# Cross-attention kernel: three-term bf16 split of q and k moved to full-partition tiles, with a separate block-diagonal k layout and reordered waits around it

A Trainium2 kernel in raw Bass, reviewed for correctness before it was run.

## The reference

~~~python
import numpy as np
import jax
import jax.numpy as jnp
def _softmax(x, axis=-1):
    return jax.nn.softmax(x, axis=axis)
def _gelu(x):
    return jax.nn.gelu(x, approximate=True)
def _silu(x):
    return jax.nn.silu(x)
def _sigmoid(x):
    return jax.nn.sigmoid(x)
def _layernorm(x, axis=-1, eps=1e-05):
    m = jnp.mean(x, axis=axis, keepdims=True)
    v = jnp.var(x, axis=axis, keepdims=True)
    return (x - m) / jnp.sqrt(v + eps)
def _scatter_add(tgt, idx, src, axis=0):
    return tgt.at[idx].add(src)
def _segment_sum(src, seg, n):
    return jax.ops.segment_sum(src, seg, n)
kernel_name = 'mk_pixart_seq_d1_seqx_r8_85653b'
def setup_inputs(seed: int=0):
    np.random.seed(seed)
    _w = jnp.asarray
    def _rec_inputs():
        import jax
        import jax.numpy as jnp
        _rk = jax.random.key(seed)
        x = -0.0003929 + 0.9999 * jax.random.normal(jax.random.fold_in(_rk, 1), (128, 64, 128), jnp.float32)
        _lenS = 64 - jax.random.randint(jax.random.fold_in(_rk, 7), (128,), 0, max(1, 64 // 4) + 1, jnp.int32)
        _lenS2 = 64 - jax.random.randint(jax.random.fold_in(_rk, 8), (128,), 0, max(1, 64 // 4) + 1, jnp.int32)
        _ctx_1024P = jax.random.normal(jax.random.fold_in(_rk, 11), (128, 16, 128), jnp.float32)
        _ctx_1024c = jax.random.dirichlet(jax.random.fold_in(_rk, 511), 0.3 * jnp.ones((16,), jnp.float32), (128, 64))
        _ctx_1024t = jnp.einsum('bsk,bkd->bsd', _ctx_1024c, _ctx_1024P)
        _ctx_1024t = _ctx_1024t * jax.lax.rsqrt(jnp.mean(jnp.square(_ctx_1024t)) + 1e-12) * 0.953939
        ctx_1024 = -1.39393e-06 + 0.999914 * (_ctx_1024t + 0.3 * jax.random.normal(jax.random.fold_in(_rk, 611), (128, 64, 128), jnp.float32))
        cond_1024 = -0.00920427 + 1.00102 * jax.random.normal(jax.random.fold_in(_rk, 12), (128, 128), jnp.float32)
        return (x, ctx_1024, cond_1024)
    x, ctx_1024, cond_1024 = _rec_inputs()
    def _L0_xcond_setup():
        import jax, jax.numpy as jnp
        import numpy as np
        EPS = 1e-05
        def _ada_ln(x, c, W_ss, b_ss):
            mu = jnp.mean(x, axis=-1, keepdims=True)
            var = jnp.mean((x - mu) ** 2, axis=-1, keepdims=True)
            h = (x - mu) / jnp.sqrt(var + EPS)
            ss = jax.nn.silu(c) @ W_ss + b_ss
            scale, bias = jnp.split(ss, 2, axis=-1)
            return (1.0 + scale)[:, None, :] * h + bias[:, None, :]
        key = jax.random.key(seed)
        ks = jax.random.split(key, 12)
        B, Lq, Lkv, H = (8, 256, 64, 128)
        s = 0.02
        return {'x_q': jax.random.normal(ks[0], (B, Lq, H), jnp.float32), 'x_kv': jax.random.normal(ks[1], (B, Lkv, H), jnp.float32), 't_vec': jax.random.normal(ks[2], (B, H), jnp.float32), 'Wq': jax.random.normal(ks[3], (H, H), jnp.float32) * s, 'bq': jnp.zeros((H,), jnp.float32), 'Wkv': jax.random.normal(ks[4], (H, 2 * H), jnp.float32) * s, 'bkv': jnp.zeros((2 * H,), jnp.float32), 'Wp': jax.random.normal(ks[5], (H, H), jnp.float32) * s, 'bp': jnp.zeros((H,), jnp.float32), 'Wss_q': jax.random.normal(ks[6], (H, 2 * H), jnp.float32) * s, 'bss_q': jnp.zeros((2 * H,), jnp.float32), 'Wss_kv': jax.random.normal(ks[7], (H, 2 * H), jnp.float32) * s, 'bss_kv': jnp.zeros((2 * H,), jnp.float32)}
    _L0_xcond_all = _L0_xcond_setup()
    _L0_xcond_in = {k: v for k, v in _L0_xcond_all.items() if k in ('Wq', 'bq', 'Wkv', 'bkv', 'Wp', 'bp', 'Wss_q', 'bss_q', 'Wss_kv', 'bss_kv')}
    del _L0_xcond_all
    return {'x': x, 'ctx_1024': ctx_1024, 'cond_1024': cond_1024, 'L0_xcond_Wq': _L0_xcond_in['Wq'], 'L0_xcond_bq': _L0_xcond_in['bq'], 'L0_xcond_Wkv': _L0_xcond_in['Wkv'], 'L0_xcond_bkv': _L0_xcond_in['bkv'], 'L0_xcond_Wp': _L0_xcond_in['Wp'], 'L0_xcond_bp': _L0_xcond_in['bp'], 'L0_xcond_Wss_q': _L0_xcond_in['Wss_q'], 'L0_xcond_bss_q': _L0_xcond_in['bss_q'], 'L0_xcond_Wss_kv': _L0_xcond_in['Wss_kv'], 'L0_xcond_bss_kv': _L0_xcond_in['bss_kv']}
def reference(x, ctx_1024, cond_1024, L0_xcond_Wq, L0_xcond_bq, L0_xcond_Wkv, L0_xcond_bkv, L0_xcond_Wp, L0_xcond_bp, L0_xcond_Wss_q, L0_xcond_bss_q, L0_xcond_Wss_kv, L0_xcond_bss_kv):
    import jax
    import jax.numpy as jnp
    def _L0_xcond_ref(x_q, x_kv, t_vec, Wq, bq, Wkv, bkv, Wp, bp, Wss_q, bss_q, Wss_kv, bss_kv):
        import jax, jax.numpy as jnp
        import numpy as np
        EPS = 1e-05
        def _ada_ln(x, c, W_ss, b_ss):
            mu = jnp.mean(x, axis=-1, keepdims=True)
            var = jnp.mean((x - mu) ** 2, axis=-1, keepdims=True)
            h = (x - mu) / jnp.sqrt(var + EPS)
            ss = jax.nn.silu(c) @ W_ss + b_ss
            scale, bias = jnp.split(ss, 2, axis=-1)
            return (1.0 + scale)[:, None, :] * h + bias[:, None, :]
        B, Lq, H = x_q.shape
        Lkv = x_kv.shape[1]
        nh = 16
        dh = H // nh
        xq = _ada_ln(x_q, t_vec, Wss_q, bss_q)
        xkv = _ada_ln(x_kv, t_vec, Wss_kv, bss_kv)
        q = (xq @ Wq + bq).reshape(B, Lq, nh, dh)
        kv = (xkv @ Wkv + bkv).reshape(B, Lkv, 2, nh, dh)
        k = kv[:, :, 0]
        v = kv[:, :, 1]
        scores = jnp.einsum('bqhd,bkhd->bhqk', q, k) / jnp.sqrt(jnp.float32(dh))
        attn = jax.nn.softmax(scores, axis=-1)
        out = jnp.einsum('bhqk,bkhd->bqhd', attn, v).reshape(B, Lq, H)
        return x_q + (out @ Wp + bp)
    x = _L0_xcond_ref(x, ctx_1024, cond_1024, L0_xcond_Wq, L0_xcond_bq, L0_xcond_Wkv, L0_xcond_bkv, L0_xcond_Wp, L0_xcond_bp, L0_xcond_Wss_q, L0_xcond_bss_q, L0_xcond_Wss_kv, L0_xcond_bss_kv)
    return x
_drawn_inputs = setup_inputs
def setup_inputs(seed=0):
    import zlib
    import numpy as np
    out = dict(_drawn_inputs(seed))
    spreads = {'L0_xcond_bq': (0.0, 0.8),
     'L0_xcond_bkv': (0.0, 0.366),
     'L0_xcond_bp': (0.0, 0.1),
     'L0_xcond_bss_q': (0.0, 0.8),
     'L0_xcond_bss_kv': (0.0, 0.8)}
    factors = {'cond_1024': 7.614, 'L0_xcond_Wq': 8.0, 'L0_xcond_Wss_q': 8.0, 'L0_xcond_Wss_kv': 7.146}
    for name, (base, spread) in spreads.items():
        noise = np.random.default_rng([zlib.crc32(name.encode()), seed]).standard_normal(out[name].shape)
        drawn = base * np.exp(spread * noise) if base else spread * noise
        out[name] = jnp.asarray(drawn.astype(out[name].dtype))
    for name, factor in factors.items():
        out[name] = (out[name] * factor).astype(out[name].dtype)
    return out
~~~

## The kernel before

This version failed with a data race:

~~~text
RaceCondition: Serialization hazard (Pool instruction with Q7 core 4 reading SBUF partitions 64-79 then Pool instruction with Q7 core 0 reading SBUF partitions 64-79): the earlier instruction is Pool instruction #18 and engine Pool is only synchronized with Pool instructions through #17 when the current instruction issues; two Q7 cores both reading, or both writing, the same 16 SBUF partitions at the same time can corrupt data and hang the Pool engine (seen on trn2 hardware). Make the Pool engine wait for the earlier instruction's completion before it issues the current one.
Earlier instruction:
I-214 :  PL TensorTensor wait:S[q_hi]>=1 out=[dt.float32@qk_res_set:[[1024, 128], [1, 512]]] in=[dt.float32@qk_set:[[1024, 128], [1, 512]], dt.bfloat16@qparts_set:[[1536, 128], [1, 512]]] op=AluOpType.subtract  update:S[q_res]++1
Current instruction:
I-217 :  PL TensorTensor out=[dt.float32@qk_res_set+66048:[[1024, 64], [1, 512]]] in=[dt.float32@qk_set+66048:[[1024, 64], [1, 512]], dt.bfloat16@kparts_set+196672:[[3072, 64], [128, 8], [1, 64]]] op=AluOpType.subtract  update:S[k_res]++1
~~~

~~~python
import concourse.bass as bass
from concourse import mybir
from contextlib import ExitStack
def cross_attention_kernel(
    nc: bass.Bass,
    x: bass.AP,
    ctx_in: bass.AP,
    cond: bass.AP,
    Wq: bass.AP,
    bq: bass.AP,
    Wkv: bass.AP,
    bkv: bass.AP,
    Wp: bass.AP,
    bp: bass.AP,
    Wss_q: bass.AP,
    bss_q: bass.AP,
    Wss_kv: bass.AP,
    bss_kv: bass.AP,
    out: bass.AP,
):
    fp32 = mybir.dt.float32
    bf16 = mybir.dt.bfloat16
    ALU = mybir.AluOpType
    ACT = mybir.ActivationFunctionType
    AX = mybir.AxisListType
    B, L, H = x.shape
    NH = 16
    DH = H // NH
    EPS = 1e-5
    SCALE = float(DH) ** -0.5
    P = 128
    HP = NH // 2
    R = 2 * DH
    NP = 4
    GB = 2 * NP
    COLS = GB * L
    GROUPS = B // GB
    Q_TERMS = [0, 0, 0, 1, 1, 2]
    K_TERMS = [0, 1, 2, 0, 1, 0]
    TERMS = len(Q_TERMS)
    SROWS = TERMS * R
    AROWS = SROWS + 4
    NEWTON = 3
    MAGIC = 0x5F3759DF
    VC = 32
    x_g = x.rearrange("(g n b) s h -> g (b s) n h", n=NP, b=2)
    c_g = ctx_in.rearrange("(g n b) s h -> g (b s) n h", n=NP, b=2)
    o_g = out.rearrange("(g n b) s h -> g (b s) n h", n=NP, b=2)
    ctx = ExitStack()
    with ctx:
        def sb(name, shape, dt=fp32):
            return ctx.enter_context(nc.sbuf_tensor(name, shape, dt))
        def sem(name):
            return ctx.enter_context(nc.semaphore(name))
        wq = sb("wq", [P, H])
        wkv = sb("wkv", [P, 2 * H])
        wp = sb("wp", [P, H])
        wq_r = sb("wq_r", [P, H])
        wk_r = sb("wk_r", [P, H])
        wss = sb("wss", [P, 2, 2 * H])
        row_bss = sb("row_bss", [1, 2, 2 * H])
        row_bq = sb("row_bq", [1, H])
        row_bkv = sb("row_bkv", [1, 2 * H])
        row_bq_r = sb("row_bq_r", [1, H])
        row_bk_r = sb("row_bk_r", [1, H])
        bp_all = sb("bp_all", [P, H])
        ones_row = sb("ones_row", [1, P])
        ident = sb("ident", [P, P])
        ident_b = sb("ident_b", [P, P], bf16)
        head_ones = sb("head_ones", [2 * 64, GB, 2, L], bf16)
        cnd = sb("cnd", [P, H])
        sig = sb("sig", [P, H])
        sil = sb("sil", [P, H])
        silT = sb("silT", [P, B])
        ada = sb("ada", [P, 4, B])
        fb = sb("fb", [P, 3, B])
        X = sb("X", [P, 2, NP, H])
        C = sb("C", [P, 2, NP, H])
        XB = sb("XB", [P, 2, NP, H])
        bstat = sb("bstat", [P, 2 * NP, 6])
        meanvar = sb("meanvar", [P, 2 * NP, 2])
        rstd = sb("rstd", [P, 2 * NP])
        var_eps = sb("var_eps", [P, 2 * NP])
        newton = sb("newton", [P, 2, 2 * NP])
        XN = sb("XN", [P, 2 * NP, H])
        xT = sb("xT", [P, COLS])
        cT = sb("cT", [P, COLS])
        qk = sb("qk", [P, 2, COLS])
        qk_res = sb("qk_res", [P, 2, COLS])
        qparts = sb("qparts", [P, 3, COLS], bf16)
        kparts = sb("kparts", [P, 3, GB, 2, L], bf16)
        QS = [sb(f"QS{i}", [P, HP, COLS], bf16) for i in range(2)]
        KS = [sb(f"KS{i}", [P, HP, GB, 2 * L], bf16) for i in range(2)]
        VB = [sb(f"VB{i}", [P, GB, HP, VC]) for i in range(2)]
        nmax = sb("nmax", [P, 2, HP, NP])
        nmax_b = sb("nmax_b", [P, 2, 2 * HP * NP], bf16)
        nmaxT = sb("nmaxT", [P, P], bf16)
        E = sb("E", [P, 2, COLS])
        U = sb("U", [P, 2, COLS])
        rden = sb("rden", [P, 2, NP * 4, 2])
        ON = sb("ON", [P, NP, 2, 4, 2, DH])
        OT = sb("OT", [P, COLS])
        Y = sb("Y", [P, NP, H])
        def bank(name):
            return ctx.enter_context(nc.psum_tensor(name, [P, 512], fp32))
        S_ps = [bank("S0"), bank("S1")]
        T_ps = [bank("T0"), bank("T1")]
        O_ps = [bank("O0"), bank("O1")]
        M_ps = [bank("M0"), bank("M1")]
        w_in = sem("w_in")
        w_ready = sem("w_ready")
        cond_in = sem("cond_in")
        ident_zero = sem("ident_zero")
        ident_ready = sem("ident_ready")
        ones_ready = sem("ones_ready")
        zeros_ready = sem("zeros_ready")
        kones_in = sem("kones_in")
        cond_exp = sem("cond_exp")
        cond_dve = sem("cond_dve")
        silu_ready = sem("silu_ready")
        silT_done = sem("silT_done")
        silT_ready = sem("silT_ready")
        ada_done = sem("ada_done")
        ada_ready = sem("ada_ready")
        fb_done = sem("fb_done")
        fb_ready = sem("fb_ready")
        x_in, c_in, y_out, m_in = sem("x_in"), sem("c_in"), sem("y_out"), sem("m_in")
        q_in = [sem(f"q_in{i}") for i in range(3)]
        k_in = [sem(f"k_in{i}") for i in range(3)]
        bstat_ready, meanvar_ready = sem("bstat_ready"), sem("meanvar_ready")
        root = [sem(f"root{i}") for i in range(3 + 3 * NEWTON)]
        xn_ready, cn_ready, xb_ready = sem("xn_ready"), sem("cn_ready"), sem("xb_ready")
        s_done = [sem(f"s_done{j}") for j in range(HP)]
        max_done = [sem(f"max_done{j}") for j in range(HP)]
        nmax_hi, nmax_lo = sem("nmax_hi"), sem("nmax_lo")
        mT_done, mT_ready = sem("mT_done"), sem("mT_ready")
        xT_done, cT_done = sem("xT_done"), sem("cT_done")
        xT_ready, cT_ready = sem("xT_ready"), sem("cT_ready")
        q_done, k_done, v_done = sem("q_done"), sem("k_done"), sem("v_done")
        q_ready, k_ready, v_ready = sem("q_ready"), sem("k_ready"), sem("v_ready")
        hi_ready = [sem("q_hi"), sem("k_hi")]
        res_ready = [sem("q_res"), sem("k_res")]
        mid_ready = [sem("q_mid"), sem("k_mid")]
        lo_ready = [sem("q_lo"), sem("k_lo")]
        st_done = [sem(f"st_done{j}") for j in range(HP)]
        exp_done = [sem(f"exp_done{j}") for j in range(HP)]
        pv_done = [sem(f"pv_done{j}") for j in range(HP)]
        u_ready = [sem("u_ready0"), sem("u_ready1")]
        ut_done = [sem("ut_done0"), sem("ut_done1")]
        rden_ready = [sem("rden_ready0"), sem("rden_ready1")]
        on_ready = [sem("on_ready0"), sem("on_ready1")]
        ot_done, ot_ready, yp_done, y_ready = sem("ot_done"), sem("ot_ready"), sem("yp_done"), sem("y_ready")
        N_W = 10
        def steps(eng, step):
            step(-1, 1, tail=False, attn=False, prep=True, stats=True)
            step(0, 0, tail=False, attn=True, prep=True, stats=True)
            n = (GROUPS - 3) // 2 * 2
            with eng.Fori(1, 1 + n, 2) as t:
                step(t, 1, tail=True, attn=True, prep=True, stats=True)
                step(t + 1, 0, tail=True, attn=True, prep=True, stats=True)
            for t in range(1 + n, GROUPS + 1):
                step(t, t % 2, tail=True, attn=t < GROUPS, prep=t + 1 < GROUPS, stats=t + 2 < GROUPS)
        def by_batch(ap):
            return ap.rearrange("p (b s) -> p b s", b=GB)
        def per_batch(src, g):
            return src[:, bass.ds(g * GB, GB)].unsqueeze(2).to_broadcast([P, GB, L])
        block = ctx.enter_context(nc.Block())
        @block.sync
        def _(sp):
            sp.dma_start(cnd[:, :], cond).then_inc(cond_in, 16)
            sp.dma_start(wss[:, 0, :], Wss_q).then_inc(w_in, 16)
            sp.dma_start(wss[:, 1, :], Wss_kv).then_inc(w_in, 16)
            sp.dma_start(row_bss[:, 0, :], bss_q.unsqueeze(0)).then_inc(w_in, 16)
            sp.dma_start(row_bss[:, 1, :], bss_kv.unsqueeze(0)).then_inc(w_in, 16)
            sp.dma_start(X[:, 0], x_g[0]).then_inc(x_in, 16)
            sp.dma_start(C[:, 0], c_g[0]).then_inc(c_in, 16)
            sp.dma_start(wq[:, :], Wq).then_inc(w_in, 16)
            sp.dma_start(wkv[:, :], Wkv).then_inc(w_in, 16)
            sp.dma_start(wp[:, :], Wp).then_inc(w_in, 16)
            sp.dma_start(row_bq[:, :], bq.unsqueeze(0)).then_inc(w_in, 16)
            sp.dma_start(row_bkv[:, :], bkv.unsqueeze(0)).then_inc(w_in, 16)
            sp.dma_start(bp_all[:, :], bp.partition_broadcast(P)).then_inc(w_in, 16)
            sp.wait_ge(ones_ready, 2)
            for i in range(2):
                for r in range(4):
                    sp.dma_start(KS[i][SROWS + r:SROWS + r + 1, :, :, :],
                                 head_ones[64 * (r % 2):64 * (r % 2) + HP, :, :, :]).then_inc(kones_in, 16)
            def step(t, par, tail, attn, prep, stats):
                if stats:
                    if not isinstance(t, int) or t >= 0:
                        sp.wait_ge(xb_ready, t + 1)
                    sp.dma_start(X[:, par], x_g[t + 2]).then_inc(x_in, 16)
                    sp.dma_start(C[:, par], c_g[t + 2]).then_inc(c_in, 16)
                if prep:
                    dst = KS[1 - par]
                    if tail:
                        sp.wait_ge(st_done[HP - 1], t)
                    for part, ready in ((0, hi_ready), (1, mid_ready), (2, lo_ready)):
                        if part == 1 and tail:
                            sp.wait_ge(y_ready, t)
                            sp.dma_start(o_g[t - 1], Y[:, :, :]).then_inc(y_out, 16)
                        sp.wait_ge(ready[1], t + 2)
                        for term in range(TERMS):
                            if K_TERMS[term] != part:
                                continue
                            sp.dma_start(dst[term * R:(term + 1) * R, :, :, :],
                                         kparts[:, part, :, :, :]).then_inc(k_in[part], 16)
                elif tail:
                    sp.wait_ge(y_ready, t)
                    sp.dma_start(o_g[t - 1], Y[:, :, :]).then_inc(y_out, 16)
            steps(sp, step)
            sp.wait_ge(y_out, 16 * GROUPS)
            sp.wait_ge(kones_in, 16 * 8)
        @block.gpsimd
        def _(pool):
            nc.gpsimd.memset(ident[:, :], 0.0).then_inc(ident_zero, 1)
            nc.gpsimd.memset(ident_b[:, :], 0.0).then_inc(ident_zero, 1)
            pool.wait_ge(ident_zero, 2)
            for m in (ident, ident_b):
                nc.gpsimd.affine_select(out=m[:, :], in_=m[:, :], compare_op=ALU.not_equal, fill=1.0, base=0,
                                        pattern=[[-1, P]], channel_multiplier=1).then_inc(ident_ready, 1)
            pool.wait_ge(w_in, 16 * N_W)
            def normalise_group(g, par):
                pool.wait_ge(x_in, 16)
                pool.wait_ge(root[-1], g + 1)
                if not isinstance(g, int) or g >= 1:
                    pool.wait_ge(xT_done, g)
                    pool.wait_ge(cT_done, g)
                for n in range(2 * NP):
                    src = (X if n < NP else C)[:, par, n % NP, :]
                    ins = nc.gpsimd.tensor_scalar(XN[:, n, :], src, meanvar[:, n, 0:1], rstd[:, n:n + 1],
                                                  ALU.subtract, ALU.mult)
                    if n == NP - 1:
                        ins.then_inc(xn_ready, 1)
                ins.then_inc(cn_ready, 1)
            normalise_group(0, 0)
            def step(t, par, tail, attn, prep, stats):
                if prep:
                    pool.wait_ge(hi_ready[0], t + 2)
                    nc.gpsimd.tensor_tensor(qk_res[:, 0, :], qk[:, 0, :], qparts[:, 0, :],
                                            ALU.subtract).then_inc(res_ready[0], 1)
                    pool.wait_ge(hi_ready[1], t + 2)
                    for h2 in range(2):
                        p = slice(64 * h2, 64 * h2 + 64)
                        ins = nc.gpsimd.tensor_tensor(by_batch(qk_res[p, 1, :]), by_batch(qk[p, 1, :]),
                                                      kparts[p, 0, :, h2, :], ALU.subtract)
                    ins.then_inc(res_ready[1], 1)
                    pool.wait_ge(mid_ready[0], t + 2)
                    if attn:
                        pool.wait_ge(q_in[2], 16 * Q_TERMS.count(2) * (t + 1))
                    nc.gpsimd.tensor_tensor(qparts[:, 2, :], qk_res[:, 0, :], qparts[:, 1, :],
                                            ALU.subtract).then_inc(lo_ready[0], 1)
                    pool.wait_ge(mid_ready[1], t + 2)
                    if attn:
                        pool.wait_ge(k_in[2], 16 * K_TERMS.count(2) * (t + 1))
                    for h2 in range(2):
                        p = slice(64 * h2, 64 * h2 + 64)
                        ins = nc.gpsimd.tensor_tensor(kparts[p, 2, :, h2, :], by_batch(qk_res[p, 1, :]),
                                                      kparts[p, 1, :, h2, :], ALU.subtract)
                    ins.then_inc(lo_ready[1], 1)
                    if tail:
                        pool.wait_ge(y_ready, t)
                    nc.gpsimd.tensor_tensor(XB[:, 1 - par], X[:, 1 - par],
                                            bp_all[:, :].unsqueeze(1).to_broadcast([P, NP, H]),
                                            ALU.add).then_inc(xb_ready, 1)
                if stats:
                    normalise_group(t + 2, par)
            steps(pool, step)
        @block.scalar
        def _(act):
            act.wait_ge(cond_in, 16)
            nc.scalar.activation(sig[:, :], cnd[:, :], ACT.Exp, scale=-1.0).then_inc(cond_exp, 1)
            def step(t, par, tail, attn, prep, stats):
                q_dst = QS[1 - par]
                def q_stack(part):
                    for term in range(TERMS):
                        if Q_TERMS[term] == part:
                            act.dma_start(q_dst[term * R:(term + 1) * R, :, :],
                                          qparts[:, part, :]).then_inc(q_in[part], 16)
                def first(i):
                    act.wait_ge((q_ready, k_ready)[i], t + 2)
                    if attn:
                        act.wait_ge(q_in[0] if i == 0 else k_in[0],
                                    16 * (Q_TERMS if i == 0 else K_TERMS).count(0) * (t + 1))
                    cut(i, 0, qk, hi_ready[i])
                def cut(i, part, src, ready):
                    if i == 0:
                        nc.scalar.activation(qparts[:, part, :], src[:, 0, :], ACT.Copy).then_inc(ready, 1)
                        return
                    for h2 in range(2):
                        p = slice(64 * h2, 64 * h2 + 64)
                        ins = nc.scalar.activation(kparts[p, part, :, h2, :], by_batch(src[p, 1, :]), ACT.Copy)
                    ins.then_inc(ready, 1)
                def exp(j):
                    act.wait_ge(st_done[j], t + 1)
                    if j >= 2:
                        act.wait_ge(pv_done[j - 2], t + 1)
                    elif tail:
                        act.wait_ge(pv_done[j + 6], t)
                    nc.scalar.activation(E[:, j % 2, :], T_ps[j % 2][:, :], ACT.Exp,
                                         scale=SCALE).then_inc(exp_done[j], 1)
                def unnormalised(half):
                    act.wait_ge(pv_done[4 * half + 3], t + 1)
                    if tail:
                        act.wait_ge(ut_done[half], t)
                    nc.scalar.activation(U[:, half, :], O_ps[half][:, :], ACT.Copy).then_inc(u_ready[half], 1)
                def middle(i):
                    act.wait_ge(res_ready[i], t + 2)
                    if attn:
                        act.wait_ge(q_in[1] if i == 0 else k_in[1],
                                    16 * (Q_TERMS if i == 0 else K_TERMS).count(1) * (t + 1))
                    cut(i, 1, qk_res, mid_ready[i])
                if attn:
                    act.wait_ge(mT_done, t + 1)
                    if tail:
                        act.wait_ge(m_in, 16 * t)
                    nc.scalar.activation(nmaxT[:, :], M_ps[0][:, 0:P // 2].bitcast(bf16),
                                         ACT.Copy).then_inc(mT_ready, 1)
                    act.wait_ge(mT_ready, t + 1)
                    act.dma_start(QS[par][SROWS:AROWS, :, :], nmaxT[:, :]).then_inc(m_in, 16)
                if prep:
                    if not attn:
                        act.wait_ge(zeros_ready, 1)
                    first(0)
                    first(1)
                    act.wait_ge(hi_ready[0], t + 2)
                    q_stack(0)
                    act.wait_ge(v_done, t + 2)
                    v_src = M_ps[1][:, :].rearrange("p (n hp h2 d) -> p n hp h2 d", n=NP, hp=HP, h2=2)
                    v_dst = VB[1 - par][:, :, :, :].rearrange("p (n b) hp c -> p n b hp c", b=2)
                    for b in range(2):
                        for h2 in range(2):
                            ins = nc.scalar.activation(
                                v_dst[64 * h2:64 * h2 + 64, :, b, :, h2 * DH:(h2 + 1) * DH],
                                v_src[64 * b:64 * b + 64, :, :, h2, :], ACT.Copy)
                    ins.then_inc(v_ready, 1)
                if attn:
                    exp(0)
                    exp(1)
                if prep:
                    middle(0)
                if attn:
                    exp(2)
                if prep:
                    middle(1)
                    act.wait_ge(mid_ready[0], t + 2)
                    q_stack(1)
                if attn:
                    exp(3)
                    exp(4)
                    unnormalised(0)
                    exp(5)
                    exp(6)
                if prep:
                    act.wait_ge(lo_ready[0], t + 2)
                    q_stack(2)
                if attn:
                    exp(7)
                    unnormalised(1)
            steps(act, step)
        @block.vector
        def _(dve):
            nc.vector.memset(ones_row[:, :], 1.0).then_inc(ones_ready, 1)
            nc.vector.memset(head_ones[:, :, :, :].bitcast(fp32), 0.0).then_inc(cond_dve, 1)
            for v in VB:
                nc.vector.memset(v[:, :, :, :], 0.0).then_inc(cond_dve, 1)
            dve.wait_ge(cond_dve, 3)
            nc.vector.memset(head_ones[0:HP, :, 0, :], 1.0)
            nc.vector.memset(head_ones[64:64 + HP, :, 1, :], 1.0).then_inc(ones_ready, 1)
            for v in VB:
                nc.vector.memset(v[0:64, :, :, R:R + 1], 1.0)
                nc.vector.memset(v[64:128, :, :, R + 1:R + 2], 1.0).then_inc(cond_dve, 1)
            dve.wait_ge(cond_dve, 5)
            nc.vector.memset(kparts[:, :, :, :, :].bitcast(fp32), 0.0).then_inc(zeros_ready, 1)
            dve.wait_ge(w_in, 16 * N_W)
            for dst, src in ((wq_r, wq[:, :]), (wk_r, wkv[:, 0:H]), (row_bq_r, row_bq[:, :]),
                             (row_bk_r, row_bkv[:, 0:H])):
                ins = nc.vector.tensor_copy(dst[:, :].rearrange("i (r hp) -> i r hp", r=R),
                                            src.rearrange("i (hp r) -> i r hp", r=R))
            ins.then_inc(w_ready, 1)
            dve.wait_ge(cond_exp, 1)
            nc.vector.tensor_scalar(sig[:, :], sig[:, :], 1.0, None, ALU.add).then_inc(cond_dve, 1)
            dve.wait_ge(cond_dve, 6)
            nc.vector.reciprocal(sig[:, :], sig[:, :]).then_inc(cond_dve, 1)
            dve.wait_ge(cond_dve, 7)
            nc.vector.tensor_tensor(sil[:, :], cnd[:, :], sig[:, :], ALU.mult).then_inc(silu_ready, 1)
            dve.wait_ge(silT_done, 1)
            nc.vector.tensor_copy(silT[:, :], M_ps[0][:, 0:B]).then_inc(silT_ready, 1)
            dve.wait_ge(ada_done, 1)
            a4 = M_ps[1][:, :].rearrange("p (a b) -> p a b", a=4)
            nc.vector.tensor_scalar(ada[:, 0:4:2, :], a4[:, 0:4:2, :], 1.0, None, ALU.add)
            nc.vector.tensor_copy(ada[:, 1:4:2, :], a4[:, 1:4:2, :]).then_inc(ada_ready, 1)
            dve.wait_ge(fb_done, 1)
            nc.vector.tensor_copy(fb[:, :, :], M_ps[0][:, 0:3 * B].rearrange("p (a b) -> p a b", a=3))\
                .then_inc(fb_ready, 1)
            dve.wait_ge(fb_ready, 1)
            dve.wait_ge(ada_ready, 1)
            def statistics(g, par):
                dve.wait_ge(x_in, 16 * (g + 1))
                dve.wait_ge(c_in, 16 * (g + 1))
                for n in range(2 * NP):
                    ins = nc.vector.bn_stats(bstat[:, n, :], (X if n < NP else C)[:, par, n % NP, :])
                ins.then_inc(bstat_ready, 1)
                dve.wait_ge(x_in, 16)
                if not isinstance(g, int) or g >= 1:
                    dve.wait_ge(cn_ready, g)
                dve.wait_ge(bstat_ready, g + 1)
                for n in range(2 * NP):
                    ins = nc.vector.bn_aggr(meanvar[:, n, :], bstat[:, n, :])
                ins.then_inc(meanvar_ready, 1)
                i32 = mybir.dt.int32
                dve.wait_ge(meanvar_ready, g + 1)
                nc.vector.tensor_scalar(var_eps[:, :], meanvar[:, :, 1], EPS, None, ALU.add).then_inc(root[0], 1)
                dve.wait_ge(root[0], g + 1)
                nc.vector.tensor_scalar(newton[:, 0, :].bitcast(i32), var_eps[:, :].bitcast(i32), 1, None,
                                        ALU.logical_shift_right).then_inc(root[1], 1)
                dve.wait_ge(root[1], g + 1)
                nc.vector.tensor_scalar(rstd[:, :].bitcast(i32), newton[:, 0, :].bitcast(i32), -1.0, float(MAGIC),
                                        ALU.mult, ALU.add).then_inc(root[2], 1)
                for i in range(NEWTON):
                    link = root[2 + 3 * i:6 + 3 * i]
                    dve.wait_ge(link[0], g + 1)
                    nc.vector.tensor_tensor(newton[:, 0, :], rstd[:, :], rstd[:, :], ALU.mult).then_inc(link[1], 1)
                    dve.wait_ge(link[1], g + 1)
                    nc.vector.scalar_tensor_tensor(newton[:, 1, :], newton[:, 0, :], -0.5, var_eps[:, :],
                                                   ALU.mult, ALU.mult).then_inc(link[2], 1)
                    dve.wait_ge(link[2], g + 1)
                    nc.vector.scalar_tensor_tensor(rstd[:, :], newton[:, 1, :], 1.5, rstd[:, :],
                                                   ALU.add, ALU.mult).then_inc(link[3], 1)
            statistics(0, 0)
            def step(t, par, tail, attn, prep, stats):
                def maximum(j):
                    dve.wait_ge(s_done[j], t + 1)
                    if j == 0 and tail:
                        dve.wait_ge(nmax_lo, t)
                    nc.vector.tensor_reduce(nmax[:, :, j, :].rearrange("p h n -> p n h"),
                                            S_ps[j % 2][:, :].rearrange("p (n h k) -> p n h k", n=NP, h=2),
                                            AX.X, ALU.max, negate=True).then_inc(max_done[j], 1)
                def divide(half):
                    src = M_ps[half][:, :].rearrange("p (n c) -> p n c", c=VC)
                    dve.wait_ge(ut_done[half], t)
                    nc.vector.reciprocal(rden[:, half], src[:, :, R:R + 2]).then_inc(rden_ready[half], 1)
                    dve.wait_ge(rden_ready[half], t)
                    if not isinstance(t, int) or t >= 2:
                        dve.wait_ge(ot_done, t - 1)
                    for h in range(2):
                        ins = nc.vector.tensor_tensor(
                            ON[:, :, half, :, h, :],
                            src[:, :, h * DH:(h + 1) * DH].rearrange("p (n j) d -> p n j d", n=NP),
                            rden[:, half, :, h].rearrange("p (n j) -> p n j", n=NP).unsqueeze(3)
                                .to_broadcast([P, NP, 4, DH]), ALU.mult)
                    ins.then_inc(on_ready[half], 1)
                def add_v_bias():
                    dve.wait_ge(ot_done, t)
                    if not isinstance(t, int) or t >= 2:
                        dve.wait_ge(yp_done, t - 1)
                    nc.vector.tensor_tensor(by_batch(OT[:, :]), by_batch(M_ps[0][:, :]),
                                            per_batch(fb[:, 2, :], t - 1), ALU.add).then_inc(ot_ready, 1)
                def add_x():
                    dve.wait_ge(yp_done, t)
                    dve.wait_ge(xb_ready, t)
                    if not isinstance(t, int) or t >= 2:
                        dve.wait_ge(y_out, 16 * (t - 1))
                    nc.vector.tensor_tensor(Y[:, :, :], M_ps[1][:, :].rearrange("p (n h) -> p n h", n=NP),
                                            XB[:, 1 - par], ALU.add).then_inc(y_ready, 1)
                if attn:
                    maximum(0)
                    maximum(1)
                if tail:
                    divide(0)
                if attn:
                    maximum(2)
                if tail:
                    divide(1)
                if attn:
                    maximum(3)
                    maximum(4)
                if tail:
                    add_v_bias()
                if attn:
                    maximum(5)
                    maximum(6)
                if tail:
                    add_x()
                if attn:
                    maximum(7)
                    dve.wait_ge(max_done[HP - 1], t + 1)
                    if tail:
                        dve.wait_ge(mT_done, t)
                    flat = nmax[:, :, :, :].rearrange("p h j n -> p (h j n)")
                    nc.vector.tensor_copy(nmax_b[:, 0, :], flat).then_inc(nmax_hi, 1)
                    dve.wait_ge(nmax_hi, t + 1)
                    nc.vector.tensor_tensor(nmax_b[:, 1, :], flat, nmax_b[:, 0, :],
                                            ALU.subtract).then_inc(nmax_lo, 1)
                if prep:
                    dve.wait_ge(xT_done, t + 2)
                    if attn:
                        dve.wait_ge(q_done, t + 1)
                    nc.vector.tensor_tensor(by_batch(xT[:, :]), by_batch(M_ps[0][:, :]),
                                            per_batch(ada[:, 0, :], t + 1), ALU.mult).then_inc(xT_ready, 1)
                    dve.wait_ge(cT_done, t + 2)
                    if attn:
                        dve.wait_ge(v_done, t + 1)
                    nc.vector.tensor_tensor(by_batch(cT[:, :]), by_batch(M_ps[1][:, :]),
                                            per_batch(ada[:, 2, :], t + 1), ALU.mult).then_inc(cT_ready, 1)
                    for i, done, ready, ps in ((0, q_done, q_ready, M_ps[1]), (1, k_done, k_ready, M_ps[0])):
                        dve.wait_ge(done, t + 2)
                        if attn:
                            dve.wait_ge(hi_ready[i], t + 1)
                            dve.wait_ge(res_ready[i], t + 1)
                        nc.vector.tensor_tensor(by_batch(qk[:, i, :]), by_batch(ps[:, :]),
                                                per_batch(fb[:, i, :], t + 1), ALU.add).then_inc(ready, 1)
                if stats:
                    statistics(t + 2, par)
            steps(dve, step)
        @block.tensor
        def _(pe):
            pe.wait_ge(ident_ready, 2)
            pe.wait_ge(silu_ready, 1)
            nc.tensor.transpose(M_ps[0][:, 0:B], sil[:, :], ident[:, :]).then_inc(silT_done, 1)
            pe.wait_ge(ones_ready, 1)
            pe.wait_ge(w_in, 16 * N_W)
            pe.wait_ge(silT_ready, 1)
            for a in range(4):
                dst = M_ps[1][:, a * B:(a + 1) * B]
                cols = slice(a % 2 * H, (a % 2 + 1) * H)
                nc.tensor.matmul(dst, wss[:, a // 2, cols], silT[:, :], start=True, stop=False)
                ins = nc.tensor.matmul(dst, row_bss[:, a // 2, cols], ones_row[:, :], start=False, stop=True)
            ins.then_inc(ada_done, 1)
            pe.wait_ge(ada_ready, 1)
            pe.wait_ge(w_ready, 1)
            for a, (w, row, src) in enumerate(((wq_r[:, :], row_bq_r[:, :], 1), (wk_r[:, :], row_bk_r[:, :], 3),
                                               (wkv[:, H:2 * H], row_bkv[:, H:2 * H], 3))):
                dst = M_ps[0][:, a * B:(a + 1) * B]
                nc.tensor.matmul(dst, w, ada[:, src, :], start=True, stop=False)
                ins = nc.tensor.matmul(dst, row, ones_row[:, :], start=False, stop=True)
            ins.then_inc(fb_done, 1)
            pe.wait_ge(fb_ready, 1)
            def step(t, par, tail, attn, prep, stats):
                def scores_q(j):
                    if j >= 2:
                        pe.wait_ge(max_done[j - 2], t + 1)
                    elif tail:
                        pe.wait_ge(max_done[j + 6], t)
                    for b in range(2):
                        for n in range(NP):
                            c = (2 * n + b) * L
                            ins = nc.tensor.matmul(
                                S_ps[j % 2][64 * b:64 * b + 64, n * 2 * L:(n + 1) * 2 * L],
                                QS[par][0:SROWS, j, c:c + L], KS[par][0:SROWS, j, 2 * n + b, :],
                                start=True, stop=True)
                    ins.then_inc(s_done[j], 1)
                def scores_k(j):
                    if j >= 2:
                        pe.wait_ge(exp_done[j - 2], t + 1)
                    elif tail:
                        pe.wait_ge(exp_done[j + 6], t)
                    for b in range(GB):
                        ins = nc.tensor.matmul(T_ps[j % 2][:, b * L:(b + 1) * L],
                                               KS[par][0:AROWS, j, b, :],
                                               QS[par][0:AROWS, j, b * L:(b + 1) * L], start=True, stop=True)
                    ins.then_inc(st_done[j], 1)
                def values(j):
                    pe.wait_ge(exp_done[j], t + 1)
                    if tail and j % 4 == 0:
                        pe.wait_ge(u_ready[j // 4], t)
                    r = 32 * (j % 4)
                    for b in range(GB):
                        ins = nc.tensor.matmul(O_ps[j // 4][r:r + VC, b * L:(b + 1) * L],
                                               VB[par][:, b, j, :], E[:, j % 2, b * L:(b + 1) * L],
                                               start=True, stop=True)
                    ins.then_inc(pv_done[j], 1)
                def outputs_back(half):
                    pe.wait_ge(u_ready[half], t)
                    if attn:
                        pe.wait_ge((k_ready, v_ready)[half], t + 1)
                    elif half == 0:
                        pe.wait_ge(mT_ready, t)
                    else:
                        pe.wait_ge(y_ready, t - 1)
                    for n in range(NP):
                        ins = nc.tensor.transpose(M_ps[half][:, n * P:(n + 1) * P],
                                                  U[:, half, n * P:(n + 1) * P], ident[:, :])
                    ins.then_inc(ut_done[half], 1)
                def outputs_feature():
                    pe.wait_ge(on_ready[0], t)
                    pe.wait_ge(on_ready[1], t)
                    for n in range(NP):
                        ins = nc.tensor.transpose(M_ps[0][:, n * P:(n + 1) * P], ON[:, n].rearrange("p a j h d -> p (a j h d)"), ident[:, :])
                    ins.then_inc(ot_done, 1)
                def project_out():
                    pe.wait_ge(ot_ready, t)
                    for n in range(NP):
                        ins = nc.tensor.matmul(M_ps[1][:, n * H:(n + 1) * H], OT[:, n * P:(n + 1) * P],
                                               wp[:, :], start=True, stop=True)
                    ins.then_inc(yp_done, 1)
                if attn:
                    for part in range(3):
                        pe.wait_ge(q_in[part], 16 * Q_TERMS.count(part) * (t + 1))
                        pe.wait_ge(k_in[part], 16 * K_TERMS.count(part) * (t + 1))
                    scores_q(0)
                    scores_q(1)
                if tail:
                    outputs_back(0)
                if attn:
                    scores_q(2)
                if tail:
                    outputs_back(1)
                if attn:
                    scores_q(3)
                    scores_q(4)
                if tail:
                    outputs_feature()
                if attn:
                    scores_q(5)
                    scores_q(6)
                if tail:
                    project_out()
                if attn:
                    scores_q(7)
                if prep:
                    for n0, normal, done, ps in ((0, xn_ready, xT_done, M_ps[0]), (NP, cn_ready, cT_done, M_ps[1])):
                        pe.wait_ge(normal, t + 2)
                        if tail:
                            pe.wait_ge(y_ready if n0 else ot_ready, t)
                        elif attn:
                            pe.wait_ge(v_ready if n0 else k_ready, t + 1)
                        for n in range(NP):
                            ins = nc.tensor.transpose(ps[:, n * P:(n + 1) * P], XN[:, n0 + n, :], ident[:, :])
                        ins.then_inc(done, 1)
                if attn:
                    pe.wait_ge(nmax_lo, t + 1)
                    if prep:
                        pe.wait_ge(xT_ready, t + 2)
                    elif tail:
                        pe.wait_ge(ot_ready, t)
                    nc.tensor.transpose(M_ps[0][:, 0:P // 2].bitcast(bf16),
                                        nmax_b[:, :, :].rearrange("p a c -> p (a c)"),
                                        ident_b[:, :]).then_inc(mT_done, 1)
                if prep:
                    pe.wait_ge(cT_ready, t + 2)
                    pe.wait_ge(xT_ready, t + 2)
                    nc.tensor.matmul(M_ps[1][:, :], wq_r[:, :], xT[:, :],
                                     start=True, stop=True).then_inc(q_done, 1)
                    if attn:
                        pe.wait_ge(mT_ready, t + 1)
                    nc.tensor.matmul(M_ps[0][:, :], wk_r[:, :], cT[:, :],
                                     start=True, stop=True).then_inc(k_done, 1)
                    pe.wait_ge(q_ready, t + 2)
                    for n in range(NP):
                        ins = nc.tensor.matmul(M_ps[1][:, n * H:(n + 1) * H], cT[:, n * P:(n + 1) * P],
                                               wkv[:, H:2 * H], start=True, stop=True)
                    ins.then_inc(v_done, 1)
                if attn:
                    pe.wait_ge(m_in, 16 * (t + 1))
                    if not tail:
                        pe.wait_ge(kones_in, 16 * 8)
                    pe.wait_ge(v_ready, t + 1)
                    scores_k(0)
                    scores_k(1)
                    for j in range(HP):
                        values(j)
                        if j + 2 < HP:
                            scores_k(j + 2)
            steps(pe, step)
_INS = ['x', 'ctx_1024', 'cond_1024', 'L0_xcond_Wq', 'L0_xcond_bq', 'L0_xcond_Wkv', 'L0_xcond_bkv', 'L0_xcond_Wp',
        'L0_xcond_bp', 'L0_xcond_Wss_q', 'L0_xcond_bss_q', 'L0_xcond_Wss_kv', 'L0_xcond_bss_kv']
_OUTS = [((128, 64, 128), 'float32')]
def kernel(**inputs):
    import numpy as _np
    import concourse.bacc as _bacc
    from concourse import mybir as _mybir
    from concourse.bass_utils import run_bass_kernel_spmd as _run
    nc = _bacc.Bacc("TRN2", target_bir_lowering=False, num_devices=1)
    arrays, args = {}, []
    for name in _INS:
        a = _np.ascontiguousarray(inputs[name])
        arrays[f"in_{name}_dram"] = a
        args.append(nc.dram_tensor(f"in_{name}_dram", a.shape, _mybir.dt.from_np(a.dtype), kind="ExternalInput").ap())
    for i, (shape, dtype) in enumerate(_OUTS):
        dt = _mybir.dt.from_np(_np.dtype(dtype))
        args.append(nc.dram_tensor(f"out_{i}_dram", shape, dt, kind="ExternalOutput").ap())
    cross_attention_kernel(nc, *args)
    r = _run(nc, [arrays], core_ids=[0])
    got = tuple(r.results[0][f"out_{i}_dram"] for i in range(len(_OUTS)))
    return got[0]
~~~

## The change

The change makes every GpSimd instruction of the split cover all 128 partitions, so that each Q7 core keeps its own 16 partitions from one instruction to the next. The high, middle and low bf16 parts of q and k now live in one dense tile `parts`. VectorE then copies each k part into `kspread`, a zeroed tile that holds the per-head block-diagonal layout which the DMAs stack into `KS`. GpSimd also waits for the next group's statistics before the `XB` add, so `xb_ready` carries that ordering to the sync engine's loads.

~~~diff
--- before.py
+++ after.py
@@ -86,10 +86,10 @@
         xT = sb("xT", [P, COLS])
         cT = sb("cT", [P, COLS])
         qk = sb("qk", [P, 2, COLS])
         qk_res = sb("qk_res", [P, 2, COLS])
-        qparts = sb("qparts", [P, 3, COLS], bf16)
-        kparts = sb("kparts", [P, 3, GB, 2, L], bf16)
+        parts = sb("parts", [P, 2, 3, COLS], bf16)
+        kspread = sb("kspread", [P, 3, GB, 2, L], bf16)
         QS = [sb(f"QS{i}", [P, HP, COLS], bf16) for i in range(2)]
         KS = [sb(f"KS{i}", [P, HP, GB, 2 * L], bf16) for i in range(2)]
         VB = [sb(f"VB{i}", [P, GB, HP, VC]) for i in range(2)]
         nmax = sb("nmax", [P, 2, HP, NP])
@@ -141,8 +141,9 @@
         hi_ready = [sem("q_hi"), sem("k_hi")]
         res_ready = [sem("q_res"), sem("k_res")]
         mid_ready = [sem("q_mid"), sem("k_mid")]
         lo_ready = [sem("q_lo"), sem("k_lo")]
+        kspread_ready = [sem(f"kspread_ready{i}") for i in range(3)]
         st_done = [sem(f"st_done{j}") for j in range(HP)]
         exp_done = [sem(f"exp_done{j}") for j in range(HP)]
         pv_done = [sem(f"pv_done{j}") for j in range(HP)]
         u_ready = [sem("u_ready0"), sem("u_ready1")]
@@ -163,8 +164,13 @@
         def by_batch(ap):
             return ap.rearrange("p (b s) -> p b s", b=GB)
         def per_batch(src, g):
             return src[:, bass.ds(g * GB, GB)].unsqueeze(2).to_broadcast([P, GB, L])
+        def used_up(eng, i, part, t):
+            if i == 0:
+                eng.wait_ge(q_in[part], 16 * Q_TERMS.count(part) * (t + 1))
+            else:
+                eng.wait_ge(kspread_ready[part], t + 1)
         block = ctx.enter_context(nc.Block())
         @block.sync
         def _(sp):
             sp.dma_start(cnd[:, :], cond).then_inc(cond_in, 16)
@@ -194,18 +200,18 @@
                 if prep:
                     dst = KS[1 - par]
                     if tail:
                         sp.wait_ge(st_done[HP - 1], t)
-                    for part, ready in ((0, hi_ready), (1, mid_ready), (2, lo_ready)):
+                    for part in range(3):
                         if part == 1 and tail:
                             sp.wait_ge(y_ready, t)
                             sp.dma_start(o_g[t - 1], Y[:, :, :]).then_inc(y_out, 16)
-                        sp.wait_ge(ready[1], t + 2)
+                        sp.wait_ge(kspread_ready[part], t + 2)
                         for term in range(TERMS):
                             if K_TERMS[term] != part:
                                 continue
                             sp.dma_start(dst[term * R:(term + 1) * R, :, :, :],
-                                         kparts[:, part, :, :, :]).then_inc(k_in[part], 16)
+                                         kspread[:, part, :, :, :]).then_inc(k_in[part], 16)
                 elif tail:
                     sp.wait_ge(y_ready, t)
                     sp.dma_start(o_g[t - 1], Y[:, :, :]).then_inc(y_out, 16)
             steps(sp, step)
@@ -219,48 +225,39 @@
             for m in (ident, ident_b):
                 nc.gpsimd.affine_select(out=m[:, :], in_=m[:, :], compare_op=ALU.not_equal, fill=1.0, base=0,
                                         pattern=[[-1, P]], channel_multiplier=1).then_inc(ident_ready, 1)
             pool.wait_ge(w_in, 16 * N_W)
-            def normalise_group(g, par):
-                pool.wait_ge(x_in, 16)
+            def await_statistics(g):
                 pool.wait_ge(root[-1], g + 1)
                 if not isinstance(g, int) or g >= 1:
                     pool.wait_ge(xT_done, g)
                     pool.wait_ge(cT_done, g)
+            def normalise_group(g, par):
                 for n in range(2 * NP):
                     src = (X if n < NP else C)[:, par, n % NP, :]
                     ins = nc.gpsimd.tensor_scalar(XN[:, n, :], src, meanvar[:, n, 0:1], rstd[:, n:n + 1],
                                                   ALU.subtract, ALU.mult)
                     if n == NP - 1:
                         ins.then_inc(xn_ready, 1)
                 ins.then_inc(cn_ready, 1)
+            await_statistics(0)
             normalise_group(0, 0)
             def step(t, par, tail, attn, prep, stats):
                 if prep:
-                    pool.wait_ge(hi_ready[0], t + 2)
-                    nc.gpsimd.tensor_tensor(qk_res[:, 0, :], qk[:, 0, :], qparts[:, 0, :],
-                                            ALU.subtract).then_inc(res_ready[0], 1)
-                    pool.wait_ge(hi_ready[1], t + 2)
-                    for h2 in range(2):
-                        p = slice(64 * h2, 64 * h2 + 64)
-                        ins = nc.gpsimd.tensor_tensor(by_batch(qk_res[p, 1, :]), by_batch(qk[p, 1, :]),
-                                                      kparts[p, 0, :, h2, :], ALU.subtract)
-                    ins.then_inc(res_ready[1], 1)
-                    pool.wait_ge(mid_ready[0], t + 2)
-                    if attn:
-                        pool.wait_ge(q_in[2], 16 * Q_TERMS.count(2) * (t + 1))
-                    nc.gpsimd.tensor_tensor(qparts[:, 2, :], qk_res[:, 0, :], qparts[:, 1, :],
-                                            ALU.subtract).then_inc(lo_ready[0], 1)
-                    pool.wait_ge(mid_ready[1], t + 2)
-                    if attn:
-                        pool.wait_ge(k_in[2], 16 * K_TERMS.count(2) * (t + 1))
-                    for h2 in range(2):
-                        p = slice(64 * h2, 64 * h2 + 64)
-                        ins = nc.gpsimd.tensor_tensor(kparts[p, 2, :, h2, :], by_batch(qk_res[p, 1, :]),
-                                                      kparts[p, 1, :, h2, :], ALU.subtract)
-                    ins.then_inc(lo_ready[1], 1)
+                    for i in range(2):
+                        pool.wait_ge(hi_ready[i], t + 2)
+                        nc.gpsimd.tensor_tensor(qk_res[:, i, :], qk[:, i, :], parts[:, i, 0, :],
+                                                ALU.subtract).then_inc(res_ready[i], 1)
+                    for i in range(2):
+                        pool.wait_ge(mid_ready[i], t + 2)
+                        if attn:
+                            used_up(pool, i, 2, t)
+                        nc.gpsimd.tensor_tensor(parts[:, i, 2, :], qk_res[:, i, :], parts[:, i, 1, :],
+                                                ALU.subtract).then_inc(lo_ready[i], 1)
                     if tail:
                         pool.wait_ge(y_ready, t)
+                    if stats:
+                        await_statistics(t + 2)
                     nc.gpsimd.tensor_tensor(XB[:, 1 - par], X[:, 1 - par],
                                             bp_all[:, :].unsqueeze(1).to_broadcast([P, NP, H]),
                                             ALU.add).then_inc(xb_ready, 1)
                 if stats:
@@ -275,23 +272,19 @@
                 def q_stack(part):
                     for term in range(TERMS):
                         if Q_TERMS[term] == part:
                             act.dma_start(q_dst[term * R:(term + 1) * R, :, :],
-                                          qparts[:, part, :]).then_inc(q_in[part], 16)
+                                          parts[:, 0, part, :]).then_inc(q_in[part], 16)
                 def first(i):
                     act.wait_ge((q_ready, k_ready)[i], t + 2)
                     if attn:
-                        act.wait_ge(q_in[0] if i == 0 else k_in[0],
-                                    16 * (Q_TERMS if i == 0 else K_TERMS).count(0) * (t + 1))
-                    cut(i, 0, qk, hi_ready[i])
-                def cut(i, part, src, ready):
-                    if i == 0:
-                        nc.scalar.activation(qparts[:, part, :], src[:, 0, :], ACT.Copy).then_inc(ready, 1)
-                        return
-                    for h2 in range(2):
-                        p = slice(64 * h2, 64 * h2 + 64)
-                        ins = nc.scalar.activation(kparts[p, part, :, h2, :], by_batch(src[p, 1, :]), ACT.Copy)
-                    ins.then_inc(ready, 1)
+                        used_up(act, i, 0, t)
+                    nc.scalar.activation(parts[:, i, 0, :], qk[:, i, :], ACT.Copy).then_inc(hi_ready[i], 1)
+                def middle(i):
+                    act.wait_ge(res_ready[i], t + 2)
+                    if attn:
+                        used_up(act, i, 1, t)
+                    nc.scalar.activation(parts[:, i, 1, :], qk_res[:, i, :], ACT.Copy).then_inc(mid_ready[i], 1)
                 def exp(j):
                     act.wait_ge(st_done[j], t + 1)
                     if j >= 2:
                         act.wait_ge(pv_done[j - 2], t + 1)
@@ -303,14 +296,8 @@
                     act.wait_ge(pv_done[4 * half + 3], t + 1)
                     if tail:
                         act.wait_ge(ut_done[half], t)
                     nc.scalar.activation(U[:, half, :], O_ps[half][:, :], ACT.Copy).then_inc(u_ready[half], 1)
-                def middle(i):
-                    act.wait_ge(res_ready[i], t + 2)
-                    if attn:
-                        act.wait_ge(q_in[1] if i == 0 else k_in[1],
-                                    16 * (Q_TERMS if i == 0 else K_TERMS).count(1) * (t + 1))
-                    cut(i, 1, qk_res, mid_ready[i])
                 if attn:
                     act.wait_ge(mT_done, t + 1)
                     if tail:
                         act.wait_ge(m_in, 16 * t)
@@ -370,9 +357,9 @@
             for v in VB:
                 nc.vector.memset(v[0:64, :, :, R:R + 1], 1.0)
                 nc.vector.memset(v[64:128, :, :, R + 1:R + 2], 1.0).then_inc(cond_dve, 1)
             dve.wait_ge(cond_dve, 5)
-            nc.vector.memset(kparts[:, :, :, :, :].bitcast(fp32), 0.0).then_inc(zeros_ready, 1)
+            nc.vector.memset(kspread[:, :, :, :, :].bitcast(fp32), 0.0).then_inc(zeros_ready, 1)
             dve.wait_ge(w_in, 16 * N_W)
             for dst, src in ((wq_r, wq[:, :]), (wk_r, wkv[:, 0:H]), (row_bq_r, row_bq[:, :]),
                              (row_bk_r, row_bkv[:, 0:H])):
                 ins = nc.vector.tensor_copy(dst[:, :].rearrange("i (r hp) -> i r hp", r=R),
@@ -428,8 +415,16 @@
                     nc.vector.scalar_tensor_tensor(rstd[:, :], newton[:, 1, :], 1.5, rstd[:, :],
                                                    ALU.add, ALU.mult).then_inc(link[3], 1)
             statistics(0, 0)
             def step(t, par, tail, attn, prep, stats):
+                def spread(part, ready):
+                    dve.wait_ge(ready[1], t + 2)
+                    if attn:
+                        dve.wait_ge(k_in[part], 16 * K_TERMS.count(part) * (t + 1))
+                    for h2 in range(2):
+                        p = slice(64 * h2, 64 * h2 + 64)
+                        ins = nc.vector.tensor_copy(kspread[p, part, :, h2, :], by_batch(parts[p, 1, part, :]))
+                    ins.then_inc(kspread_ready[part], 1)
                 def maximum(j):
                     dve.wait_ge(s_done[j], t + 1)
                     if j == 0 and tail:
                         dve.wait_ge(nmax_lo, t)
@@ -509,10 +504,14 @@
                             dve.wait_ge(hi_ready[i], t + 1)
                             dve.wait_ge(res_ready[i], t + 1)
                         nc.vector.tensor_tensor(by_batch(qk[:, i, :]), by_batch(ps[:, :]),
                                                 per_batch(fb[:, i, :], t + 1), ALU.add).then_inc(ready, 1)
+                    spread(0, hi_ready)
                 if stats:
                     statistics(t + 2, par)
+                if prep:
+                    spread(1, mid_ready)
+                    spread(2, lo_ready)
             steps(dve, step)
         @block.tensor
         def _(pe):
             pe.wait_ge(ident_ready, 2)
~~~

## The check

The check is the build for the chip, then a run in the instruction-level simulator with its race detector on. The run must end, and the outputs must be finite and agree with the reference within bounds. The ways it can end:

A. it passes
B. a data race: two accesses to the same memory (SBUF, PSUM or DRAM) that nothing orders, a PSUM bank conflict among them
C. a semaphore race: a wait that different increments can meet, or an increment or clear that is not ordered with a wait and can change what the wait sees
D. deadlock or hang: instructions wait on each other for ever, whether the build finds the cycle, the simulator stops, or the run times out
E. NaN or inf turns up in an output or on the way
F. wrong values: finite, but they differ from the reference by more than the check allows
G. a read of memory that was never written or still holds another tile's data, or an access out of bounds
H. the build refuses the kernel: no space, an operand or instruction that the hardware rules do not allow, or a check of the builder such as low-precision accumulation
I. the chip stops the program with an error

## The review, before the run

**Reported hazard.** The old k subtractions started at partition 64, which moved partitions 64-79 from Q7 core 4 to core 0. Every GpSimd operand now starts at partition 0 and spans 128 partitions: `parts[:, i, 0, :]`, `qk_res[:, i, :]`, `XB`, `XN` and the identity setup. GpSimd re-reads its own `qk_res` only after `mid_ready[i]`, which ACT raises after waiting on `res_ready[i]`.

**`parts`, k side (`i == 1`).**
- Part 0 is written by ACT and read by GpSimd `res` and DVE `spread(0)`. The next write waits `kspread_ready[0] >= t+1`; ACT's previous `middle(1)` had already waited on `res_ready[1]`.
- Part 1 is rewritten after `kspread_ready[1] >= t+1` and `res_ready[1] >= t+2`. That second wait places it after the previous GpSimd `lo`.
- Part 2 is written by GpSimd after `used_up(pool, 1, 2, t)`, and `spread(2)` waits `lo_ready[1]`.

**`parts`, q side.** Each rewrite waits `q_in[part] >= 16*count*(t+1)`, with counts 3, 2 and 1. Each q DMA waits for its part: ACT waits on hi, mid or lo before `q_stack`.

**`kspread`.** The DVE zero-fill raises `zeros_ready`. ACT waits for it before the first cut, and DVE then waits `hi_ready[1]`, so the fill is ordered before `spread(0)`. Reuse waits `k_in[part] >= 16*K_TERMS.count(part)*(t+1)`. SP reads after `kspread_ready[part] >= t+2`. There are 16 preps (t = -1..14), so `kspread_ready` ends at 16 and `k_in` at 768, 512 and 256. PE's waits at t = 15 need exactly those values.

**Layout.** Partition p = r·8 + hp, with r = h2·8 + d, so h2 = p // 64. `spread` copies partitions 64·h2..64·h2+63 into slot h2 and leaves the other slot zero. The DMA to `[16, 8, 8, 128]` has the same shape as before.

**Reordered statistics wait.** `XB` at step t now needs `root[-1] >= t+3`. That comes from `statistics(t+2)`, which needs SP's load at step t, and that load waits only for `xb_ready >= t+1` from step t-1. There is no cycle. From SP's step 0 on, this also keeps two X or C loads from sharing `x_in` or `c_in` in flight. The unordered first pair (groups 0 and 1) is old, and the old run passed the group 0 wait without complaint.

Dropping `pool.wait_ge(x_in, 16)` is safe because DVE waits on X and C before `root`. The old GpSimd code read C with no `c_in` wait of its own and got past it, so the detector follows transitive order.

**Deadlock.** DVE now blocks in `spread(1)` until ACT's `middle(1)`, which follows `exp(2)`. PE's `scores_k` and `values` in that step need ACT results and, of DVE, only work that precedes the spreads. `spread(2)` needs GpSimd `lo(1)`, which precedes the statistics wait. `statistics(t+2)` precedes both late spreads. Step -1 closes the same way, and steps 15 and 16 skip prep on every engine.

**Later code the old run may not have reached.**
- `M_ps[0]` and `M_ps[1]` pass through `ut`, `on_ready`, `ot_ready`, `y_ready`, `xT_ready`, `mT_ready`, `k_ready` and `v_ready`, with a wait at every change of owner.
- `S_ps`, `T_ps` and `E` are guarded by the `j-2` or `j+6` waits, `O_ps` by `u_ready` and `U` by `ut_done`.
- No PSUM accumulation group is interleaved in a bank: the attention matmuls use `start=True, stop=True`. This fits the first-matmul rule on the Trainium skill's "PSUM — Partial Sum Buffer" page.
- `VB` reuse follows `pv_done[7]`, and `KS` reuse follows `st_done[7] >= t`.
- `y_out` reaches 16·16 = 256.

**Space and numerics.** SBUF use is about 140 KiB per partition, with about 121 named semaphores. The spread copy is bf16 to bf16 and exact. The six retained products keep scores near fp32. A rounded maximum cancels in the normalisation, because the ones columns sum the same `E`.

**Least trusted.** The spread/cut handshake across ACT, GpSimd, DVE and SP deserves the least trust, together with step 0 onward, which the failed run may not have exercised. The counts close on every trip.

A 81%, B 7%, C 3%, D 3%, E 1%, F 2%, G 1%, H 2%, I 0%.

Forecast: A

## The result

The version passed the check.

## Why

**The reported hazard.** The earlier run stopped at a GpSimd subtraction on partitions 64 up, `qk_set+66048:[[1024, 64], [1, 512]]`, issued behind one on all 128 partitions. Partitions 64-79 belonged to Q7 core 4 in the first and to core 0 in the second, and nothing ordered the two. Each subtraction is now one full-height instruction, such as `nc.gpsimd.tensor_tensor(qk_res[:, i, :], qk[:, i, :], parts[:, i, 0, :],`. The other GpSimd operands (`XN`, `XB`, `ident`, `ident_b`) also start at partition 0 and span 128, so a core keeps its own 16 partitions. Leaving the `lo` subtraction in two 64-partition halves would have kept the same pattern.

**`parts`, k side.** ACT writes parts 0 and 1, and GpSimd writes part 2. GpSimd and DVE read them. A rewrite waits through `eng.wait_ge(kspread_ready[part], t + 1)`, which means that DVE finished the previous trip's copy. ACT's rewrite of part 1 also waits `res_ready[i] >= t + 2`, and that GpSimd subtraction is issued after the previous trip's `lo`. Asking for `t + 2` of `kspread_ready` in `used_up` would have hung at step 0. ACT would stand before its own cut, waiting for `kspread_ready[0]` to reach 2, while DVE's `spread(0)` waited for the `hi_ready[1]` that this cut raises.

**`kspread`.** DVE zeroes it once, and each `spread` fills only slot `h2`, so the other slot stays zero. ACT's kept `act.wait_ge(zeros_ready, 1)` precedes the first `hi_ready[1]`, which `spread(0)` waits for. A later rewrite waits `k_in[part] >= 16 * K_TERMS.count(part) * (t + 1)`, with counts 3, 2 and 1, and SP reads only after `kspread_ready[part] >= t + 2`. Sixteen preps, t = -1 to 14, bring `k_in` to 768, 512 and 256. These are PE's waits at t = 15. A wrong slot index would have put k values in the wrong half of the block-diagonal layout and given wrong scores.

**The statistics wait.** With `await_statistics(t + 2)` ahead of the `XB` add, `xb_ready` reaching t+2 implies `root[-1]` at t+3, and so that group t+2 has landed on both `x_in` and `c_in`. SP waits for that count before it loads group t+3. From step 0 on, two X loads or two C loads are therefore never in flight together. The order of code avoids a cycle. On GpSimd the `lo` subtractions precede `await_statistics`. On DVE `statistics(t + 2, par)` precedes `spread(1)` and `spread(2)`. Either move alone, `await_statistics` above `lo` or `spread(2)` above the statistics, leaves no cycle. Both together would: DVE in `spread(2)` would wait for `lo_ready[1]`, while GpSimd ahead of its `lo` waited for the statistics behind that `spread(2)` (not run).

**Numbers.** `spread` copies bf16 to bf16, so the three-term split is unchanged. The output agreed within the bounds.

**What the evidence does not settle.** The earlier run ended before step 0's work could be judged, so it does not show whether moving the statistics wait was needed. SP issues the loads of groups 0 and 1 with no wait on `x_in` or `c_in` between them, and DVE waits for 16. The pass shows that the detector accepted this, not why.

## On a chip

The Trainium skill's "DMA: Bandwidth & Descriptors" page says that when two DMAs in flight share a semaphore, a wait can pass before the first has fully landed. By the code, groups 0 and 1 share `x_in` and `c_in` with no wait on `x_in` or `c_in` between their loads, so `x_in` or `c_in` at 16 does not by itself show that group 0 has landed. SP issues six weight and bias loads and eight `head_ones` DMAs between the two, and DVE waits for all of `w_in` before `statistics(0, 0)`. The same page says that a DMA's semaphore write lands after every earlier write from its DMA engine, so that wait also covers group 0 if a weight load issued after it, such as `wq`, runs on all 16 engines. No chip run is shown.

## The review in hindsight

The review was right. The deciding step was checking the fix against the tool message rather than only the edited lines: "Every GpSimd operand now starts at partition 0 and spans 128 partitions". That covers the setup, `XN` and `XB` instructions too, so the core-ownership hazard could not return elsewhere on that engine.

It then worked the new `kspread` handshake with real counts, "`kspread_ready` ends at 16 and `k_in` at 768, 512 and 256", and compared them with PE's waits. It also placed `lo(1)` ahead of the statistics wait and the statistics ahead of the late spreads, which rules out the cycle through `spread(2)`, `lo` and the statistics.

One point is thinner than it reads. For the first pair of loads the review says that "the old run passed the group 0 wait without complaint". That is sound for the simulator, because the old run reached work that depends on `statistics(0, 0)`. It does not explain why the shared count is accepted, and it says nothing of a chip, where such sharing is a known hazard unless another wait covers the first load, as the `w_in` wait may here.

## What to carry to other kernels

When GpSimd instructions run back to back, compare their start partitions: a slice that starts elsewhere gives the same SBUF partitions to a different Q7 core, and two cores reading them with no wait between is already refused. When a fix adds a staging copy on another engine, redo the whole handshake: who fills it, who frees it, and the count on every trip, the first and last included. When a wait is moved up on one engine, list the work behind it that other engines wait for, and check that the wait's own producer does not stand behind one of them.
